# A change to a kernel

A Trainium2 kernel in raw Bass. Each change is traced through the code before it is run; then its result is given, and at the end why.

## The inputs

From the reference program:

~~~python
kernel_name = 'mk_lm_tower_d1_tok_ids512_r4_702f9e'
~~~

The reference program's inputs, by name, type and shape:

~~~text
x: int32 [4, 512]
fside_BS_event_times: float32 [4, 512]
mask_BS_i1_0: int32 [4, 512]
L0_tok_type_emb: float32 [32, 128]
L0_tok_Wq: float32 [4, 4, 128, 128]
L0_tok_bq: float32 [4, 4, 128]
L0_tok_Wk: float32 [4, 4, 128, 128]
L0_tok_bk: float32 [4, 4, 128]
L0_tok_Wv: float32 [4, 4, 128, 128]
L0_tok_bv: float32 [4, 4, 128]
L0_tok_Wo: float32 [4, 4, 128, 128]
L0_tok_bo: float32 [4, 4, 128]
L0_tok_ln_scale: float32 [4, 4, 128]
L0_tok_ln_bias: float32 [4, 4, 128]
L0_tok_final_scale: float32 [128]
L0_tok_final_bias: float32 [128]
L0_ffn_switch_w: float32 [16, 128]
L0_ffn_switch_b: float32 [16]
L0_ffn_expert_w: float32 [16, 128, 128]
L0_ffn_expert_b: float32 [16, 128]
~~~

## The kernel

This version passes the check below. Parts that the changes do not touch are left out, as marked.

~~~python
from contextlib import ExitStack
import numpy as np
import concourse.bass as bass
from concourse import mybir
F32 = mybir.dt.float32
F32R = mybir.dt.float32r
BF16 = mybir.dt.bfloat16
I32 = mybir.dt.int32
U32 = mybir.dt.uint32
ALU = mybir.AluOpType
ACT = mybir.ActivationFunctionType
AX = mybir.AxisListType
P = 128
B, S = 4, 512
NC = S // P
NT = B * NC
H, L, V, E = 4, 4, 32, 16
NG = H * L
NU = NG * B
CAP = int(1.2 * B * S / E)
# ... lines 21 to 23 left out
BIG = 1.5 * 2.0 ** 23
TWO_PI = 2.0 * np.pi
PI1 = 6.28125
# ... lines 27 to 32 stand in the diff
    c = np.zeros((P, C_END), np.float32)
    c[:, C_ID:C_ID + P] = np.eye(P)
    fold = np.eye(P)
# ... lines 36 to 38 left out
    c[:, C_TRI:C_TRI + P] = np.triu(np.ones((P, P)))
# ... lines 40 to 46 left out
def tower(nc, ids, times, mask, type_emb, Wq, bq, Wk, bk, Wv, bv, Wo, bo, ln_scale, ln_bias,
          final_scale, final_bias, switch_w, switch_b, expert_w, expert_b, const, out):
    with ExitStack() as ctx:
        def sb(name, shape, dt=F32):
            return ctx.enter_context(nc.sbuf_tensor(name, shape, dt))
        def sem(name):
            return ctx.enter_context(nc.semaphore(name))
        bank = [ctx.enter_context(nc.psum_tensor(f"bank{i}", [P, 512], F32)) for i in range(8)]
        SC = bank[0:2]
        SA = bank[2:4]
        TB = bank[4]
# ... lines 58 to 64 stand in the diff
        tri = sb("tri", [P, P], BF16)
        ones = sb("ones", [P, P], BF16)
        rows = sb("rows", [P, P])
        cols = sb("cols", [P, P])
        mask_i = sb("mask_i", [P, P], I32)
        mask_b = sb("mask_b", [P, B * S], I32)
        key_mask = sb("key_mask", [P, B, S])
        masked_all = sb("masked_all", [P, B])
# ... lines 73 to 78 left out
        eb_cols = sb("eb_cols", [P, E])
        half = sb("half", [P, NC])
        eps_in = sb("eps_in", [P, NC])
        eps_sum = sb("eps_sum", [P, NC])
# ... lines 83 to 88 left out
        X = sb("X", [P, H, B, S])
# ... lines 90 to 93 left out
        bias3 = sb("bias3", [P, 3])
        w_til = sb("w_til", [P, 3, P])
        g_hi = sb("g_hi", [P, P], F32R)
# ... lines 97 to 105 stand in the diff
        zl = [sb(f"zl{i}", [P, S], F32R) for i in range(4)]
        th = [sb(f"th{i}", [P, S], F32R) for i in range(2)]
        tl = [sb(f"tl{i}", [P, S], F32R) for i in range(2)]
        val = [sb(f"val{i}", [P, NC, P + 1]) for i in range(4)]
        mcol = sb("mcol", [P, NC], BF16)
        prob = [sb(f"prob{i}", [P, S]) for i in range(NC)]
        rsum = sb("rsum", [P, NC])
# ... lines 113 to 119 stand in the diff
        top8 = sb("top8", [P, NT, 8])
        idx8 = sb("idx8", [P, NT, 8], U32)
        route1 = sb("route1", [P, NT, E], BF16)
# ... lines 123 to 132 stand in the diff
        stored = [sem("stored_even"), sem("stored_odd")]
        rows_ready, cols_t, cols_ready, eb_t, eb_ready = map(sem, "rows_ready cols_t cols_ready eb_t eb_ready".split())
        onehot_ready, emb_ready, angle_ready, wave_ready = map(sem, "onehot_ready emb_ready angle_ready wave_ready".split())
        x_ready, x_copied, mask_ready, setup = map(sem, "x_ready x_copied mask_ready setup".split())
        lncol_ready, fold_ready, w1_ready, w1_copied = map(sem, "lncol_ready fold_ready w1_ready w1_copied".split())
        bias3_ready, w_til_ready, w2_ready, w2_copied, w_ready = map(
            sem, "bias3_ready w_til_ready w2_ready w2_copied w_ready".split())
        stats_ready, mv_ready, veps_ready, rstd_ready, z_ready = map(
            sem, "stats_ready mv_ready veps_ready rstd_ready z_ready".split())
        zt_ready, zt_copied, zhi_ready, zlo_ready = map(sem, "zt_ready zt_copied zhi_ready zlo_ready".split())
        v_ready, v_copied, t_ready, th_ready = map(sem, "v_ready v_copied t_ready th_ready".split())
        sa_ready, max_ready, inj_ready, row_ready, tl_ready = map(
# ... lines 145 to 157 stand in the diff
            gg, b = g + (j + ahead) // B, (j + ahead) % B
            if isinstance(gg, int) and not 0 <= gg < NG:
                return None
# ... lines 161 to 166 stand in the diff
        def apart(eng, s, n):
            at_least(eng, s, n)
            if not isinstance(n, int):
                eng.sem_inc(passed, 1)
        def run_steps(step):
            def run(eng):
                for g in (-1, 0):
                    for j in range(B):
                        step(g, j)
                with eng.Fori(1, NG - 1) as g:
                    for j in range(B):
                        step(g, j)
                for j in range(B):
                    step(NG - 1, j)
                step(NG, 0)
            return run
        block = ctx.enter_context(nc.Block())
        @block.sync
        def _(sp):
# ... lines 186 to 216 left out
        def _(pe):
# ... lines 218 to 266 left out
            def values(u):
# ... lines 268 to 270 left out
                for c in range(NC):
                    mm = pe.matmul(XB[:, c * P:(c + 1) * P], zT[b][:, c * P:(c + 1) * P], wvo[:, :],
                                   start=True, stop=True)
                mm.then_inc(v_ready, 1)
            def project(u):
# ... lines 276 to 280 left out
                pe.matmul(TB[:, :], g_lo[:, :], zh[b][:, :], start=False, stop=True).then_inc(t_ready, 1)
            def inject(u):
                g, b, n = u
                at_least(pe, max_ready, NC * (n + 1))
                for c in range(NC):
                    mm = pe.matmul(TB[0:1, c * P:(c + 1) * P], mcol[:, c:c + 1], negident[:, :],
                                   start=False, stop=True, skip_group_check=True)
                mm.then_inc(inj_ready, 1)
            def fold_1(gw, n2):
# ... lines 290 to 293 left out
                for k in range(3):
                    mm = pe.matmul(XB[:, k * P:(k + 1) * P], w_raw[:, k, :], fold_t[:, :], start=True, stop=True)
                mm.then_inc(w1_ready, 1)
            def fold_2(gw):
                at_least(pe, w_til_ready, gw + 1)
# ... lines 299 to 304 stand in the diff
                if now: scores(now, 0)
                if j == 2 and gw is not None: fold_2(gw)
                if last: times_values(last, 2)
# ... lines 308 to 313 stand in the diff
                if now: scores(now, 1)
                if nxt: rough_scores(nxt, 2)
                if j == 1 and gw is not None:
                    at_least(pe, v_copied, gw * B - 1)
                    fold_1(gw, nxt2)
                if nxt: rough_scores(nxt, 3)
                if now: scores(now, 2)
                if nxt2:
# ... lines 322 to 385 stand in the diff
            act.dma_start(ids_b[:, :], ids.rearrange("b s -> (b s)").unsqueeze(0).to_broadcast([V, B * S])).then_inc(ld_const, 16)
            act.dma_start(emb[:, :], type_emb).then_inc(ld_const, 16)
            act.wait_ge(cols_t, 1)
            act.copy(cols[:, :], bank[0][:, 0:P]).then_inc(cols_ready, 1)
            act.wait_ge(eb_t, 1)
            act.copy(eb_cols[:, :], TB[:, 0:E]).then_inc(eb_ready, 1)
            for b in range(B):
                act.wait_ge(angle_ready, b + 1)
                act.activation(wave[:, b, :], wave[:, b, :], ACT.Sin).then_inc(wave_ready, 1)
            def exps(u, kc):
# ... lines 396 to 398 left out
                act.activation(prob[kc][:, :], SC[kc % 2][:, :], ACT.Exp,
                               bias=key_bias[:, b * NC + kc:b * NC + kc + 1]).then_inc(exp_done, 1)
            def step(g, j):
                now, nxt, nxt2 = (unit(g, j, a) for a in (0, 1, 2))
                gw = next_pair(g)
                if now: exps(now, 0)
                if j == 2 and gw is not None:
# ... lines 406 to 411 stand in the diff
                    act.copy(zT[nxt2[1]][:, :], XB[:, :]).then_inc(zt_copied, 1)
                if now: exps(now, 1)
                if j == 1 and gw is not None:
# ... lines 415 to 420 stand in the diff
                if nxt:
                    at_least(act, inj_ready, nxt[2] + 1)
                    act.activation(th[nxt[1] % 2][0:1, :], TB[0:1, :], ACT.Identity,
                                   scale=some_key[0:1, nxt[1]:nxt[1] + 1]).then_inc(row_ready, 1)
                if now: exps(now, 3)
                if nxt2:
# ... lines 427 to 450 stand in the diff
            def then(ins):
# ... lines 452 to 458 stand in the diff
            dve.memset(half[:, :], -0.5)
            dve.memset(eps_in[:, :], EPS)
            dve.memset(eps_sum[:, :], H * H * EPS)
            dve.memset(ones[:, :], 1.0)
            dve.wait_ge(ld_const, 48)
            dve.tensor_scalar(onehot[:, :], ids_b[:, :], K[0:V, C_IOTA + E:C_IOTA + E + 1], None,
# ... lines 465 to 468 left out
            dve.tensor_copy(sw_rows[:, 0:1], sw_b[ROW_SW:ROW_SW + E, :]).then_inc(rows_ready, 1)
            dve.tensor_scalar(rows[ROW_MASK:ROW_MASK + NT, :], mask_i[ROW_MASK:ROW_MASK + NT, :], 0, NEG,
                              ALU.is_equal, ALU.mult).then_inc(rows_ready, 1)
            dve.tensor_copy(tri[:, :], K[:, C_TRI:C_TRI + P])
            dve.tensor_scalar(negident[:, :], ident, -1.0, None, ALU.mult).then_inc(setup, 1)
# ... lines 474 to 497 left out
            dve.tensor_tensor(key_bias[:, :].rearrange("p (b c) -> p b c", b=B),
                              cols[:, ROW_MASK:ROW_MASK + NT].rearrange("p (b c) -> p b c", b=B),
                              some_key[:, :].unsqueeze(2).to_broadcast([P, B, NC]), ALU.mult).then_inc(mask_ready, 1)
            dve.wait_ge(mask_ready, 1)
            def maxima(u, c):
                g, b, n = u
                if c == 0:
                    apart(dve, inj_ready, n)
                apart(dve, sa_ready, NC * n + c + 1)
# ... lines 507 to 520 stand in the diff
                gw = next_pair(g)
                if nxt3 and nxt3[2] is not None and isinstance(nxt3[0], int) and nxt3[0] == 0:
                    b = nxt3[1]
                    dve.wait_ge(wave_ready, b + 1)
                    dve.wait_ge(emb_ready, b + 1)
                    dve.tensor_tensor(X[:, 0, b, :], wave[:, b, :], EMB[b][:, :], ALU.add).then_inc(x_ready, 1)
                    dve.wait_ge(x_ready, b + 1)
                if isinstance(g, int) and g == 0 and j:
                    dve.wait_ge(x_copied, B if j == 3 else j)
                if j == 2 and gw is not None:
                    at_least(dve, w2_copied, 2 * (gw + 1))
                    dve.scalar_tensor_tensor(out=g_lo[:, :], in0=XB[:, 0:P], scalar=float(SCALE), in1=g_hi[:, :].bitcast(F32),
# ... lines 533 to 538 stand in the diff
                    at_least(dve, av_done, NC * (n_ + 1))
# ... lines 540 to 558 stand in the diff
                    dve.scalar_tensor_tensor(out=tl[t][:, :], in0=TB[:, :], scalar=some_key[:, nxt[1]:nxt[1] + 1],
                                             in1=th[t][:, :].bitcast(F32), op0=ALU.mult, op1=ALU.subtract).then_inc(tl_ready, 1)
                if nxt3:
                    at_least(dve, rstd_ready, nxt3[2] + 1)
# ... lines 563 to 656 stand in the diff
                pool.tensor_copy(lncol[:, 0:1], cols[:, bass.ds(ROW_LNS + gw, 1)])
                pool.tensor_copy(lncol[:, 1:2], cols[:, bass.ds(ROW_LNB + gw, 1)]).then_inc(lncol_ready, 1)
                apart(pool, w1_ready, gw)
# ... lines 660 to 707 stand in the diff
        "L0_ffn_expert_b"]
def kernel(**inputs):
# ... lines 710 to 724 left out
~~~

## The check

Each version is built for the chip and then run in the instruction-level simulator with its race detector on. The run must end, and the outputs must be finite and agree with the reference within bounds. A version can fail by a data race, a semaphore race, a deadlock, NaN or inf, wrong values, a read of memory that it has not written, or a refusal by the build. The simulator fills memory that was never written with NaN and refuses most reads of bytes that still belong to an earlier tile. The race detector takes semaphore waits and drains, with what follows from them, as order. Queue order serves between TensorE's matmuls and transposes, except in the row-tile case below; on another engine it does not order a compute instruction's write after an earlier compute instruction's read, whatever the distance. It also counts as data races, when nothing orders them, two engines on one PSUM bank and 32-partition quadrant, reads included; two matmuls from different row tiles of one tiling mode into one bank and quadrant; and two Pool instructions in which different Q7 cores both read or both write the same 16 partitions, the cores being counted from each operand's start partition. A wait on an engine's compute instruction covers its earlier compute instructions. Most reads of SBUF or PSUM bytes last written under another tensor's name are refused, padding included.

## Change 1, to the kernel above

~~~diff
--- before.py
+++ after.py
@@ -27,6 +27,9 @@
 PI2 = float(np.float32(np.round((TWO_PI - PI1) * 2 ** 20) / 2 ** 20))
 PI3 = float(TWO_PI - PI1 - PI2)
 PI_MAX = 3.1415925
+NORMS = [(0, "heads"), (0, "y"), (1, "heads"), (1, "y"), (2, "heads"), (2, "y"), (3, "heads"), (0, "x3"),
+         (3, "y"), (1, "x3"), (2, "x3"), (3, "x3")]
+TURNS = [(0, "y"), (1, "y"), (2, "y"), (0, "x3"), (3, "y"), (1, "x3"), (2, "x3"), (3, "x3")]
 ROW_BQ, ROW_BK, ROW_BV, ROW_LNB, ROW_SW, ROW_LNS, ROW_MASK, ROW_TIME = 0, 16, 32, 48, 64, 80, 96, 112
 C_ID, C_FOLD, C_TRI, C_DIV, C_OFF, C_IOTA, C_END = 0, 128, 256, 384, 512, 640, 657
 def shape_constants():
@@ -58,7 +61,8 @@
         XB = bank[5]
         OB = [t[:, 0:258].rearrange("p (c d) -> p c d", c=2) for t in bank[6:8]]
         EMB = [bank[i] for i in (1, 2, 3, 7)]
-        CUM = bank[2][:, 0:NT * E].rearrange("p (j e) -> p j e", e=E)
+        LOGIT = TB[:, 0:NC * E].rearrange("p (c e) -> p c e", e=E)
+        CUM = TB[:, 0:NC * E].rearrange("p (c e) -> p c e", e=E)
         K = sb("K", [P, C_END])
         ident = K[:, C_ID:C_ID + P]
         negident = sb("negident", [P, P], BF16)
@@ -97,9 +101,9 @@
         g_lo = sb("g_lo", [P, P], F32R)
         wvo = sb("wvo", [P, P])
         stats = sb("stats", [P, NC, 6])
-        mv = sb("mv", [P, NC, 2])
+        mv = [sb(f"mv{i}", [P, NC, 2]) for i in range(2)]
         veps = sb("veps", [P, NC])
-        rstd = sb("rstd", [P, NC])
+        rstd = [sb(f"rstd{i}", [P, NC]) for i in range(2)]
         z = [sb(f"z{i}", [P, NC, P]) for i in range(2)]
         zT = [sb(f"zT{i}", [P, S]) for i in range(4)]
         zh = [sb(f"zh{i}", [P, S], F32R) for i in range(4)]
@@ -113,7 +117,8 @@
         h0 = sb("h0", [P, B, S])
         h1 = sb("h1", [P, NT, P])
         x3 = sb("x3", [P, NT, P])
-        x3T = sb("x3T", [P, B * S])
+        x3_0 = sb("x3_0", [P, NT])
+        square = sb("square", [P, B, NC, P], BF16)
         negsq = sb("negsq", [P, NC])
         logit = sb("logit", [P, NT, E])
         lexp = sb("lexp", [P, NT, E])
@@ -123,10 +128,13 @@
         lsum = sb("lsum", [P, NT])
         rprob = sb("rprob", [P, NT])
         gate = sb("gate", [P, NT, E])
-        kept = sb("kept", [P, NT])
+        group = sb("group", [P, NT, 4])
+        member = sb("member", [P, NT, 4])
         drop = sb("drop", [P, NT])
         ew = sb("ew", [P, E, P])
-        ewT = sb("ewT", [P, E, P])
+        eh = sb("eh", [P, E, P], F32R)
+        el = sb("el", [P, E, P], F32R)
+        xg = [sb(f"xg{i}", [P, 4, P]) for i in range(2)]
         acc = [sb(f"acc{i}", [P, P]) for i in range(2)]
         acc_out = [sb(f"acc_out{i}", [P, P]) for i in range(2)]
         ld_const, ld_rows, ld_mask, ld_tail, ld_w = map(sem, "ld_const ld_rows ld_mask ld_tail ld_w".split())
@@ -145,13 +153,13 @@
             sem, "sa_ready max_ready inj_ready row_ready tl_ready".split())
         sc_ready, exp_done, av_done, rsum_ready, x_updated = map(
             sem, "sc_ready exp_done av_done rsum_ready x_updated".split())
-        ew_sub, ew_folded, ew_turned, ew_ready = map(sem, "ew_sub ew_folded ew_turned ew_ready".split())
-        y_ready, y_turned, y_copied, tail_sc, tail_exp, tail_av = map(
-            sem, "y_ready y_turned y_copied tail_sc tail_exp tail_av".split())
-        x3_ready, x3_turned, x3_copied, logit_ready, lshift_ready, lexp_ready = map(
-            sem, "x3_ready x3_turned x3_copied logit_ready lshift_ready lexp_ready".split())
-        routed, cum_ready, expert_out, expert_used, acc_ready = map(
-            sem, "routed cum_ready expert_out expert_used acc_ready".split())
+        ew_sub, ew_folded, ew_turned, ew_high, ew_ready = map(sem, "ew_sub ew_folded ew_turned ew_high ew_ready".split())
+        summed, y_ready, turned, turned_copied = map(sem, "summed y_ready turned turned_copied".split())
+        tail_sc, tail_exp, tail_av, h1_ready, x3_ready = map(sem, "tail_sc tail_exp tail_av h1_ready x3_ready".split())
+        logit_ready, lshift_ready, lexp_ready, routed, cum_ready, group_ready = map(
+            sem, "logit_ready lshift_ready lexp_ready routed cum_ready group_ready".split())
+        xg_ready, grouped, grouped_high, grouped_ready, expert_out, acc_ready = map(
+            sem, "xg_ready grouped grouped_high grouped_ready expert_out acc_ready".split())
         chain = sem("chain")
         passed = sem("passed")
         def unit(g, j, ahead):
@@ -161,6 +169,8 @@
             return gg, b, gg * B + b
         def next_pair(g):
             return None if isinstance(g, int) and g + 1 >= NG else g + 1
+        def last_pair(g):
+            return isinstance(g, int) and g == NG - 1
         def at_least(eng, s, n):
             if not isinstance(n, int) or n > 0:
                 eng.wait_ge(s, n)
@@ -299,6 +309,13 @@
                 at_least(pe, v_copied, gw * B - 1)
                 pe.matmul(XB[:, 0:P], w_til[:, 0, :], w_til[:, 1, :], start=True, stop=True)
                 pe.matmul(XB[:, P:2 * P], w_til[:, 2, :], w_raw[:, 3, :], start=True, stop=True).then_inc(w2_ready, 1)
+            def turn_experts(q):
+                pe.wait_ge(ew_folded, 4)
+                if q:
+                    pe.wait_ge(ew_ready, q)
+                for k in range(4):
+                    mm = pe.transpose(XB[:, k * P:(k + 1) * P], ew[:, 4 * q + k, :], ident)
+                mm.then_inc(ew_turned, 1)
             def step(g, j):
                 last, now, nxt, nxt2 = (unit(g, j, a) for a in (-1, 0, 1, 2))
                 gw = next_pair(g)
@@ -308,6 +325,7 @@
                 if nxt: rough_scores(nxt, 0)
                 if j == 2 and gw is not None:
                     at_least(pe, w_ready, gw + 1)
+                if last_pair(g) and j >= 2: turn_experts(2 * j - 4)
                 if nxt2: turn_z(nxt2)
                 if nxt: rough_scores(nxt, 1)
                 if last: times_values(last, 3)
@@ -322,64 +340,108 @@
                     if j == 1 and gw is not None:
                         at_least(pe, w1_copied, g + 2)
                     values(nxt2)
+                if last_pair(g) and j >= 2: turn_experts(2 * j - 3)
                 if nxt: inject(nxt)
                 if now: times_values(now, 0)
                 if now: scores(now, 3)
                 if now: times_values(now, 1)
                 if nxt2: project(nxt2)
             run_steps(step)(pe)
-            pe.wait_ge(ew_folded, 1)
-            for q in range(4):
-                if q >= 2:
-                    pe.wait_ge(ew_ready, q - 1)
-                for k in range(4):
-                    mm = pe.transpose(SA[q % 2][:, k * P:(k + 1) * P], ew[:, 4 * q + k, :], ident)
-                mm.then_inc(ew_turned, 1)
+            def turn_rows(b, what):
+                i = TURNS.index((b, what))
+                if i == 0:
+                    pe.wait_ge(ew_ready, 4)
+                pe.wait_ge(*((y_ready, b + 1) if what == "y" else (x3_ready, b + 1)))
+                if i:
+                    pe.wait_ge(turned_copied, i)
+                for c in range(NC):
+                    mm = pe.transpose(XB[:, c * P:(c + 1) * P], val[b][:, c, 0:P] if what == "y" else x3[:, b * NC + c, :], ident)
+                mm.then_inc(turned, 1)
             def tail_values(b, kc):
                 pe.wait_ge(tail_exp, NC * b + kc + 1)
-                for c in range(NC):
-                    mm = pe.matmul(OB[c // 2][:, c % 2, :], prob[kc][:, c * P:(c + 1) * P], val[0][:, kc, :],
+                if b and kc == 0:
+                    pe.wait_ge(h1_ready, b)
+                for c in range(NC):
+                    mm = pe.matmul(OB[c // 2][:, c % 2, :], prob[kc][:, c * P:(c + 1) * P], val[b][:, kc, :],
                                    start=(kc == 0 and c % 2 == 0), stop=(kc == NC - 1), skip_group_check=True)
-                if kc == NC - 1:
-                    mm.then_inc(tail_av, 1)
-            for b in range(B):
-                pe.wait_ge(y_ready, b + 1)
-                for c in range(NC):
-                    mm = pe.transpose(XB[:, c * P:(c + 1) * P], z[0][:, c, :], ident)
-                mm.then_inc(y_turned, 1)
-                for c in range(NC):
-                    mm = pe.transpose(TB[:, c * P:(c + 1) * P], z[1][:, c, :], ident)
-                mm.then_inc(y_turned, 1)
-                pe.wait_ge(y_copied, 2 * b + 2)
-                for kc in range(NC):
-                    if kc >= 2:
-                        pe.wait_ge(tail_exp, NC * b + kc - 1)
-                    pe.matmul(SC[kc % 2][:, :], zT[0][:, kc * P:(kc + 1) * P], zT[1][:, :],
-                              start=True, stop=True).then_inc(tail_sc, 1)
-                    if kc:
-                        tail_values(b, kc - 1)
-                tail_values(b, NC - 1)
-                pe.wait_ge(x3_ready, b + 1)
-                for c in range(NC):
-                    mm = pe.transpose(XB[:, c * P:(c + 1) * P], z[0][:, c, :], ident)
-                mm.then_inc(x3_turned, 1)
-                pe.wait_ge(x3_copied, b + 1)
-                for c in range(NC):
-                    mm = pe.matmul(bank[3][:, c * E:(c + 1) * E], x3T[:, (b * NC + c) * P:(b * NC + c + 1) * P],
-                                   cols[:, ROW_SW:ROW_SW + E], start=True, stop=True)
+                mm.then_inc(tail_av, 1)
+            def tail_scores(b, kc):
+                if kc == 0:
+                    pe.wait_ge(turned_copied, TURNS.index((b, "y")) + 1)
+                if NC * b + kc >= 2:
+                    pe.wait_ge(tail_exp, NC * b + kc - 1)
+                pe.matmul(SC[kc % 2][:, :], ones[:, :], square[:, b, :, :], start=True, stop=False)
+                pe.matmul(SC[kc % 2][:, :], zT[b][:, kc * P:(kc + 1) * P], zT[b][:, :],
+                          start=False, stop=True).then_inc(tail_sc, 1)
+            def attend(b):
+                tail_scores(b, 0)
+                tail_scores(b, 1)
+                if b == 2: logits(0)
+                tail_values(b, 0)
+                tail_scores(b, 2)
+                tail_values(b, 1)
+                tail_scores(b, 3)
+                if b < B - 1: turn_rows(b + 1, "y")
+                if b == 3: logits(1)
+                tail_values(b, 2)
+                tail_values(b, 3)
+            def logits(b):
+                pe.wait_ge(turned_copied, TURNS.index((b, "x3")) + 1)
+                if b:
+                    pe.wait_ge(group_ready, b)
+                for c in range(NC):
+                    mm = pe.matmul(LOGIT[:, c, :], zT[b][:, c * P:(c + 1) * P], cols[:, ROW_SW:ROW_SW + E],
+                                   start=True, stop=True)
                 mm.then_inc(logit_ready, 1)
-            pe.wait_ge(routed, B)
-            pe.matmul(CUM, tri[:, :], route1[:, :, :], start=True, stop=True)
-            for i in range(NT - 1):
-                mm = pe.matmul(CUM[:, i + 1:NT, :], ones[:, :],
-                               route1[:, i:i + 1, :].to_broadcast([P, NT - 1 - i, E]),
-                               start=False, stop=True, skip_group_check=True)
-            mm.then_inc(cum_ready, 1)
+            def count_routes(b):
+                pe.wait_ge(routed, b + 1)
+                pe.matmul(CUM, tri[:, :], route1[:, b * NC:(b + 1) * NC, :], start=True, stop=True)
+                for i in range((b + 1) * NC - 1):
+                    c = max(i + 1 - b * NC, 0)
+                    mm = pe.matmul(CUM[:, c:NC, :], ones[:, :], route1[:, i:i + 1, :].to_broadcast([P, NC - c, E]),
+                                   start=False, stop=True, skip_group_check=True)
+                mm.then_inc(cum_ready, 1)
+            def turn_groups(j):
+                if j < NT:
+                    pe.wait_ge(xg_ready, j + 1)
+                    if j >= 2:
+                        pe.wait_ge(grouped_ready, j - 1)
+                    for a in range(4):
+                        mm = pe.transpose(SA[j % 2][:, a * P:(a + 1) * P], xg[j % 2][:, a, :], ident)
+                    mm.then_inc(grouped, 1)
+            def experts(j):
+                pe.wait_ge(grouped_ready, j + 1)
+                if j < 2:
+                    pe.wait_ge(tail_exp, NC * B)
+                else:
+                    pe.wait_ge(acc_ready, j - 1)
+                o = SC[j % 2][:, :]
+                for a in range(4):
+                    js, es = slice(a * P, (a + 1) * P), slice(4 * a, 4 * a + 4)
+                    pe.matmul(o, th[j % 2][:, js], eh[:, es, :], start=(a == 0), stop=False)
+                    pe.matmul(o, th[j % 2][:, js], el[:, es, :], start=False, stop=False)
+                    mm = pe.matmul(o, tl[j % 2][:, js], eh[:, es, :], start=False, stop=(a == 3))
+                mm.then_inc(expert_out, 1)
+            turn_rows(0, "y")
+            attend(0)
+            attend(1)
+            turn_rows(0, "x3")
+            attend(2)
+            turn_rows(1, "x3")
+            count_routes(0)
+            attend(3)
+            turn_rows(2, "x3")
+            count_routes(1)
+            turn_groups(0)
             for j in range(NT):
-                for q in range(4):
-                    at_least(pe, expert_used, 4 * j + q - 1)
-                    pe.matmul(SC[q % 2][:, :], x3T[:, j * P:(j + 1) * P],
-                              ewT[:, 4 * q:4 * q + 4, :], start=True, stop=True).then_inc(expert_out, 1)
+                turn_groups(j + 1)
+                experts(j)
+                if j == 1: logits(2)
+                if j == 3:
+                    turn_rows(3, "x3")
+                    count_routes(2)
+                if j == 5: logits(3)
+                if j == 6: count_routes(3)
         @block.scalar
         def _(act):
             act.dma_start(K[:, :], const).then_inc(ld_const, 16)
@@ -406,6 +468,7 @@
                     at_least(act, w2_ready, gw + 1)
                     act.activation(g_hi[:, :], XB[:, 0:P], ACT.Identity, scale=float(SCALE)).then_inc(w2_copied, 1)
                     act.copy(wvo[:, :], XB[:, P:2 * P]).then_inc(w2_copied, 1)
+                if last_pair(g) and j >= 2: experts_high(2 * j - 4)
                 if nxt2:
                     at_least(act, zt_ready, nxt2[2] + 1)
                     act.copy(zh[nxt2[1]][:, :], XB[:, :]).then_inc(zhi_ready, 1)
@@ -415,6 +478,7 @@
                     at_least(act, w1_ready, gw + 1)
                     act.copy(w_til[:, :, :], XB[:, 0:3 * P].rearrange("p (k d) -> p k d", k=3)).then_inc(w1_copied, 1)
                 if now: exps(now, 2)
+                if last_pair(g) and j >= 2: experts_high(2 * j - 3)
                 if nxt2:
                     at_least(act, v_ready, nxt2[2] + 1)
                     act.copy(val[nxt2[1]][:, :, 0:P], XB[:, :].rearrange("p (c d) -> p c d", c=NC)).then_inc(v_copied, 1)
@@ -427,24 +491,53 @@
                     at_least(act, t_ready, nxt2[2] + 1)
                     act.activation(th[nxt2[1] % 2][:, :], TB[:, :], ACT.Identity,
                                    scale=some_key[:, nxt2[1]:nxt2[1] + 1]).then_inc(th_ready, 1)
+            def experts_high(q):
+                act.wait_ge(ew_turned, q + 1)
+                act.copy(eh[:, 4 * q:4 * q + 4, :], XB[:, :].rearrange("p (k d) -> p k d", k=4)).then_inc(ew_high, 1)
             act.wait_ge(mask_ready, 1)
             run_steps(step)(act)
-            for q in range(4):
-                act.wait_ge(ew_turned, q + 1)
-                act.copy(ewT[:, 4 * q:4 * q + 4, :], SA[q % 2][:, :].rearrange("p (k d) -> p k d", k=4)).then_inc(ew_ready, 1)
-            for b in range(B):
-                act.wait_ge(y_turned, 2 * b + 1)
-                act.copy(zT[0][:, :], XB[:, :]).then_inc(y_copied, 1)
-                act.wait_ge(y_turned, 2 * b + 2)
-                act.copy(zT[1][:, :], TB[:, :]).then_inc(y_copied, 1)
+            def turned_copy(b, i):
+                act.wait_ge(turned, i + 1)
+                act.copy(zT[b][:, :], XB[:, :]).then_inc(turned_copied, 1)
+            def attention_exps(b):
                 for kc in range(NC):
                     act.wait_ge(tail_sc, NC * b + kc + 1)
+                    if b:
+                        act.wait_ge(tail_av, NC * (b - 1) + kc + 1)
                     act.activation(prob[kc][:, :], SC[kc % 2][:, :], ACT.Exp).then_inc(tail_exp, 1)
-                act.wait_ge(x3_turned, b + 1)
-                act.copy(x3T[:, b * S:(b + 1) * S], XB[:, :]).then_inc(x3_copied, 1)
+                    if kc == 2 and b < B - 1:
+                        turned_copy(b + 1, TURNS.index((b + 1, "y")))
+            def route_exps(b):
+                js = slice(b * NC, (b + 1) * NC)
                 act.wait_ge(lshift_ready, b + 1)
-                js = slice(b * NC, (b + 1) * NC)
                 act.activation(lexp[:, js, :], lexp[:, js, :], ACT.Exp).then_inc(lexp_ready, 1)
+            def group_rows(j):
+                if j < NT:
+                    act.wait_ge(group_ready, j // NC + 1)
+                    for a in range(4):
+                        ins = act.activation(xg[j % 2][:, a, :], x3[:, j, :], ACT.Identity, scale=group[:, j, a:a + 1])
+                    ins.then_inc(xg_ready, 1)
+            turned_copy(0, 0)
+            attention_exps(0)
+            attention_exps(1)
+            turned_copy(0, TURNS.index((0, "x3")))
+            attention_exps(2)
+            route_exps(0)
+            turned_copy(1, TURNS.index((1, "x3")))
+            attention_exps(3)
+            route_exps(1)
+            turned_copy(2, TURNS.index((2, "x3")))
+            group_rows(0)
+            group_rows(1)
+            for j in range(NT):
+                act.wait_ge(grouped, j + 1)
+                if j >= 2:
+                    act.wait_ge(expert_out, j - 1)
+                act.copy(th[j % 2][:, :], SA[j % 2][:, :]).then_inc(grouped_high, 1)
+                group_rows(j + 2)
+                if j == 2: route_exps(2)
+                if j == 4: turned_copy(3, TURNS.index((3, "x3")))
+                if j == 6: route_exps(3)
         @block.vector
         def _(dve):
             count = [0]
@@ -452,7 +545,7 @@
                 count[0] += 1
                 ins.then_inc(chain, 1)
                 dve.wait_ge(chain, count[0])
-            for t in z:
+            for t in z + [x3]:
                 dve.memset(t[:, :, 0:1], 1.0)
             for t in val:
                 dve.memset(t[:, :, P:P + 1], 1.0)
@@ -507,14 +600,14 @@
                 sa = SA[c % 2][:, :]
                 dve.tensor_tensor_reduce(out=sa, in0=sa, in1=key_mask[:, b, :], scale=1.0, scalar=-3e38,
                                          op0=ALU.add, op1=ALU.max, accum_out=mcol[:, c:c + 1]).then_inc(max_ready, 1)
-            def row_stats(x, n):
+            def row_stats(x, n, i):
                 for c in range(NC):
                     ins = dve.bn_stats(stats[:, c, :], x[:, c * P:(c + 1) * P])
                 ins.then_inc(stats_ready, 1)
-                apart(dve, rstd_ready, n)
+                apart(dve, rstd_ready, n - 1)
                 apart(dve, stats_ready, n + 1)
                 for c in range(NC):
-                    ins = dve.bn_aggr(mv[:, c, :], stats[:, c, :])
+                    ins = dve.bn_aggr(mv[i][:, c, :], stats[:, c, :])
                 ins.then_inc(mv_ready, 1)
             def step(g, j):
                 last, now, nxt, nxt2, nxt3 = (unit(g, j, a) for a in (-1, 0, 1, 2, 3))
@@ -533,6 +626,7 @@
                                              op0=ALU.mult, op1=ALU.subtract)
                     dve.tensor_tensor(wvo[0:1, :], wvo[0:1, :], bo_row[:, :], ALU.add).then_inc(w_ready, 1)
                 if nxt: maxima(nxt, 0)
+                if last_pair(g) and j >= 2: experts_low(2 * j - 4)
                 if nxt: maxima(nxt, 1)
                 if last:
                     g_, b_, n_ = last
@@ -540,19 +634,22 @@
                     dve.reciprocal(rsum[:, 0:2], OB[0][:, :, P])
                     dve.reciprocal(rsum[:, 2:4], OB[1][:, :, P]).then_inc(rsum_ready, 1)
                     at_least(dve, rsum_ready, n_ + 1)
+                    if last_pair(g_):
+                        dve.wait_ge(summed, (H - 1) * (b_ + 1))
                     for c in range(NC):
-                        xs = X[:, g_ % H, b_, c * P:(c + 1) * P]
+                        xs = h0[:, b_, c * P:(c + 1) * P] if last_pair(g_) else X[:, g_ % H, b_, c * P:(c + 1) * P]
                         ins = dve.scalar_tensor_tensor(out=xs, in0=OB[c // 2][:, c % 2, 0:P], scalar=rsum[:, c:c + 1],
                                                        in1=xs, op0=ALU.mult, op1=ALU.add)
                     ins.then_inc(x_updated, 1)
                 if nxt: maxima(nxt, 2)
                 if nxt: maxima(nxt, 3)
+                if last_pair(g) and j >= 2: experts_low(2 * j - 3)
                 if nxt2:
                     at_least(dve, zt_copied, nxt2[2] + 1)
                     dve.tensor_tensor(zl[nxt2[1]][:, :], zT[nxt2[1]][:, :], zh[nxt2[1]][:, :].bitcast(F32),
                                       ALU.subtract).then_inc(zlo_ready, 1)
                 if nxt3:
-                    row_stats(X[:, nxt3[0] % H, nxt3[1], :], nxt3[2])
+                    row_stats(X[:, nxt3[0] % H, nxt3[1], :], nxt3[2], nxt3[1] % 2)
                 if nxt:
                     at_least(dve, row_ready, nxt[2] + 1)
                     t = nxt[1] % 2
@@ -563,94 +660,150 @@
                     at_least(dve, zt_ready, nxt3[2] - 1)
                     for c in range(NC):
                         ins = dve.tensor_scalar(z[nxt3[1] % 2][:, c, 1:P], X[:, nxt3[0] % H, nxt3[1], c * P + 1:(c + 1) * P],
-                                                mv[:, c, 0:1], rstd[:, c:c + 1], ALU.subtract, ALU.mult)
+                                                mv[nxt3[1] % 2][:, c, 0:1], rstd[nxt3[1] % 2][:, c:c + 1],
+                                                ALU.subtract, ALU.mult)
                     ins.then_inc(z_ready, 1)
-            run_steps(step)(dve)
-            ln = [NU]
-            def tail_stats(x):
-                row_stats(x, ln[0])
-                ln[0] += 1
-                dve.wait_ge(rstd_ready, ln[0])
-            def normalised(out_, x, c):
-                return dve.tensor_scalar(out_, x, mv[:, c, 0:1], rstd[:, c:c + 1], ALU.subtract, ALU.mult)
-            dve.wait_ge(x_updated, NU)
-            dve.wait_ge(ld_tail, 64)
-            for b in range(B):
-                hb = h0[:, b, :]
-                h3 = hb.rearrange("p (c d) -> p c d", c=NC)
-                js = slice(b * NC, (b + 1) * NC)
-                then(dve.tensor_tensor(hb, X[:, 0, b, :], X[:, 1, b, :], ALU.add))
-                then(dve.tensor_tensor(hb, hb, X[:, 2, b, :], ALU.add))
-                then(dve.tensor_tensor(hb, hb, X[:, 3, b, :], ALU.add))
-                tail_stats(hb)
-                for c in range(NC):
-                    ins = normalised(h3[:, c, :], h3[:, c, :], c)
+                if last_pair(g) and j == 1:
+                    heads_norm(0)
+                if last_pair(g) and j == 2:
+                    encoder_output(0)
+                    attention_input(0)
+                if last_pair(g) and j == 3:
+                    heads_norm(1)
+                    encoder_output(1)
+                    attention_input(1)
+            def experts_low(q):
+                dve.wait_ge(ew_high, q + 1)
+                dve.tensor_tensor(el[:, 4 * q:4 * q + 4, :], XB[:, :].rearrange("p (k d) -> p k d", k=4),
+                                  eh[:, 4 * q:4 * q + 4, :].bitcast(F32), ALU.subtract).then_inc(ew_ready, 1)
+            def stats_of(b, what, x):
+                i = NORMS.index((b, what))
+                row_stats(x, NU + i, i % 2)
+            def factors(b, what):
+                i = NORMS.index((b, what))
+                dve.wait_ge(rstd_ready, NU + i + 1)
+                return mv[i % 2][:, :, 0], mv[i % 2][:, :, 1], rstd[i % 2]
+            def normalised(out_, x, mean, factor, c):
+                return dve.tensor_scalar(out_, x, mean[:, c:c + 1], factor[:, c:c + 1], ALU.subtract, ALU.mult)
+            def heads_norm(b):
+                dve.wait_ge(x_updated, NU - B + b + 1)
+                stats_of(b, "heads", h0[:, b, :])
+            def encoder_output(b):
+                h3 = h0[:, b, :].rearrange("p (c d) -> p c d", c=NC)
+                dve.wait_ge(ld_tail, 64)
+                mean, _, factor = factors(b, "heads")
+                for c in range(NC):
+                    ins = normalised(h3[:, c, :], h3[:, c, :], mean, factor, c)
                 then(ins)
                 then(dve.tensor_tensor(h3, h3, fin_s[:, :].unsqueeze(1).to_broadcast([P, NC, P]), ALU.mult))
                 then(dve.tensor_tensor(h3, h3, fin_b[:, :].unsqueeze(1).to_broadcast([P, NC, P]), ALU.add))
-                tail_stats(hb)
-                for c in range(NC):
-                    ins = normalised(val[0][:, c, 0:P], h3[:, c, :], c)
-                then(ins)
-                then(dve.tensor_tensor(negsq[:, :], mv[:, :, 1], rstd[:, :], ALU.mult))
-                then(dve.tensor_tensor(negsq[:, :], negsq[:, :], rstd[:, :], ALU.mult))
-                dve.tensor_scalar(z[1][:, :, 0], negsq[:, :], -float(P), None, ALU.mult)
-                dve.tensor_copy(z[0][:, :, 1:P], val[0][:, :, 1:P])
-                for c in range(NC):
-                    ins = dve.tensor_scalar(z[1][:, c, 1:P], val[0][:, c, 1:P], val[0][:, c, 0:1], None, ALU.subtract)
-                ins.then_inc(y_ready, 1)
-                dve.wait_ge(tail_av, b + 1)
+                stats_of(b, "y", h0[:, b, :])
+            def attention_input(b):
+                h3 = h0[:, b, :].rearrange("p (c d) -> p c d", c=NC)
+                mean, variance, factor = factors(b, "y")
+                then(dve.tensor_tensor(negsq[:, :], variance, factor[:, :], ALU.mult))
+                then(dve.scalar_tensor_tensor(out=negsq[:, :], in0=negsq[:, :], scalar=-float(P), in1=factor[:, :],
+                                              op0=ALU.mult, op1=ALU.mult))
+                for c in range(NC):
+                    normalised(val[b][:, c, 0:P], h3[:, c, :], mean, factor, c)
+                dve.tensor_tensor(square[:, b, :, :], ident.unsqueeze(1).to_broadcast([P, NC, P]),
+                                  negsq[:, :].unsqueeze(2).to_broadcast([P, NC, P]), ALU.mult).then_inc(y_ready, 1)
+            run_steps(step)(dve)
+            def attended(b):
+                dve.wait_ge(tail_av, NC * (b + 1))
                 dve.reciprocal(rsum[:, 0:2], OB[0][:, :, P])
                 then(dve.reciprocal(rsum[:, 2:4], OB[1][:, :, P]))
                 for c in range(NC):
                     ins = dve.scalar_tensor_tensor(out=h1[:, b * NC + c, :], in0=OB[c // 2][:, c % 2, 0:P], scalar=rsum[:, c:c + 1],
-                                                   in1=h3[:, c, :], op0=ALU.mult, op1=ALU.add)
-                then(ins)
-                tail_stats(h1[:, js, :].rearrange("p c d -> p (c d)"))
-                for c in range(NC):
-                    ins = normalised(x3[:, b * NC + c, :], h1[:, b * NC + c, :], c)
-                then(ins)
-                dve.tensor_copy(z[0][:, :, 1:P], x3[:, js, 1:P]).then_inc(x3_ready, 1)
+                                                   in1=h0[:, b, c * P:(c + 1) * P], op0=ALU.mult, op1=ALU.add)
+                ins.then_inc(h1_ready, 1)
+                dve.wait_ge(h1_ready, b + 1)
+                stats_of(b, "x3", h1[:, b * NC:(b + 1) * NC, :].rearrange("p c d -> p (c d)"))
+            def experts_input(b):
+                js = slice(b * NC, (b + 1) * NC)
+                mean, _, factor = factors(b, "x3")
+                for c in range(NC):
+                    j = b * NC + c
+                    normalised(x3[:, j, 1:P], h1[:, j, 1:P], mean, factor, c)
+                then(dve.tensor_tensor(x3_0[:, js], h1[:, js, 0], mean, ALU.subtract))
+                dve.tensor_tensor(x3_0[:, js], x3_0[:, js], factor[:, :], ALU.mult).then_inc(x3_ready, 1)
+            def route(b):
+                js = slice(b * NC, (b + 1) * NC)
                 dve.wait_ge(logit_ready, b + 1)
-                then(dve.tensor_copy(logit[:, js, :], bank[3][:, 0:NC * E].rearrange("p (c e) -> p c e", e=E)))
+                then(dve.tensor_copy(logit[:, js, :], LOGIT))
                 for c in range(NC):
                     ins = dve.max(top8[:, b * NC + c, :], logit[:, b * NC + c, :])
-                then(ins)
-                for c in range(NC):
-                    ins = dve.max_index(idx8[:, b * NC + c, :], top8[:, b * NC + c, :], logit[:, b * NC + c, :])
                 then(ins)
                 dve.tensor_tensor(lexp[:, js, :], logit[:, js, :], top8[:, js, 0:1].to_broadcast([P, NC, E]),
                                   ALU.subtract).then_inc(lshift_ready, 1)
+                for c in range(NC):
+                    ins = dve.max_index(idx8[:, b * NC + c, :], top8[:, b * NC + c, :], logit[:, b * NC + c, :])
+                then(ins)
                 dve.tensor_tensor(route1[:, js, :], K[:, C_IOTA:C_IOTA + E].unsqueeze(1).to_broadcast([P, NC, E]),
                                   idx8[:, js, 0:1].to_broadcast([P, NC, E]), ALU.is_equal).then_inc(routed, 1)
+            def choose(b):
+                js = slice(b * NC, (b + 1) * NC)
                 dve.wait_ge(lexp_ready, b + 1)
-                then(dve.tensor_reduce(lsum[:, js], lexp[:, js, :], AX.X, ALU.add))
+                dve.tensor_reduce(lsum[:, js], lexp[:, js, :], AX.X, ALU.add)
+                dve.wait_ge(cum_ready, b + 1)
+                then(dve.scalar_tensor_tensor(out=gate[:, js, :], in0=CUM, scalar=float(CAP) + 0.5, in1=route1[:, js, :],
+                                              op0=ALU.is_le, op1=ALU.mult))
+                dve.tensor_reduce(group[:, js, :], gate[:, js, :].rearrange("p c (a i) -> p c a i", i=4), AX.X,
+                                  ALU.add).then_inc(group_ready, 1)
+                dve.tensor_reduce(member[:, js, :], gate[:, js, :].rearrange("p c (a i) -> p c i a", i=4), AX.X, ALU.add)
                 then(dve.reciprocal(rprob[:, js], lsum[:, js]))
-            dve.wait_ge(cum_ready, 1)
-            dve.wait_ge(routed, B)
-            then(dve.scalar_tensor_tensor(out=gate[:, :, :], in0=CUM, scalar=float(CAP) + 0.5, in1=route1[:, :, :],
-                                          op0=ALU.is_le, op1=ALU.mult))
-            then(dve.tensor_reduce(kept[:, :], gate[:, :, :], AX.X, ALU.add))
-            then(dve.tensor_scalar(drop[:, :], kept[:, :], -1.0, 1.0, ALU.mult, ALU.add))
-            then(dve.tensor_tensor(drop[:, :], drop[:, :], rprob[:, :], ALU.mult))
-            then(dve.tensor_tensor(gate[:, :, :], gate[:, :, :], rprob[:, :].unsqueeze(2).to_broadcast([P, NT, E]), ALU.mult))
-            for j in range(NT):
+                dve.wait_ge(group_ready, b + 1)
+                dve.tensor_reduce(drop[:, js], group[:, js, :], AX.X, ALU.add)
+                then(dve.tensor_tensor(member[:, js, :], member[:, js, :], rprob[:, js].unsqueeze(2).to_broadcast([P, NC, 4]),
+                                       ALU.mult))
+                then(dve.tensor_scalar(drop[:, js], drop[:, js], -1.0, 1.0, ALU.mult, ALU.add))
+                then(dve.tensor_tensor(drop[:, js], drop[:, js], rprob[:, js], ALU.mult))
+                then(dve.scalar_tensor_tensor(out=x3_0[:, js], in0=x3_0[:, js], scalar=-1.0, in1=drop[:, js],
+                                              op0=ALU.add, op1=ALU.mult))
+                then(dve.tensor_tensor(h1[:, js, 0], h1[:, js, 0], x3_0[:, js], ALU.add))
+            def grouped_low(j):
+                dve.wait_ge(grouped_high, j + 1)
+                dve.tensor_tensor(tl[j % 2][:, :], SA[j % 2][:, :], th[j % 2][:, :].bitcast(F32),
+                                  ALU.subtract).then_inc(grouped_ready, 1)
+            def add_experts(j):
                 a = acc[j % 2][:, :]
+                then(dve.scalar_tensor_tensor(out=a, in0=x3[:, j, :], scalar=drop[:, j:j + 1], in1=h1[:, j, :],
+                                              op0=ALU.mult, op1=ALU.add))
+                dve.wait_ge(expert_out, j + 1)
                 if j >= 2:
                     dve.wait_ge(stored[j % 2], 16 * (j // 2))
-                then(dve.scalar_tensor_tensor(out=a, in0=x3[:, j, :], scalar=drop[:, j:j + 1], in1=h1[:, j, :],
-                                              op0=ALU.mult, op1=ALU.add))
-                for q in range(4):
-                    dve.wait_ge(expert_out, 4 * j + q + 1)
-                    for k in range(4):
-                        ins = dve.scalar_tensor_tensor(out=a, in0=SC[q % 2][:, k * P:(k + 1) * P],
-                                                       scalar=gate[:, j, 4 * q + k:4 * q + k + 1], in1=a,
-                                                       op0=ALU.mult, op1=ALU.add)
-                        if k < 3:
-                            then(ins)
-                    ins.then_inc(expert_used, 1)
-                    dve.wait_ge(expert_used, 4 * j + q + 1)
-                dve.tensor_copy(acc_out[j % 2][:, :], a).then_inc(acc_ready, 1)
+                for i in range(4):
+                    ins = dve.scalar_tensor_tensor(out=a if i < 3 else acc_out[j % 2][:, :], in0=SC[j % 2][:, i * P:(i + 1) * P],
+                                                   scalar=member[:, j, i:i + 1], in1=a, op0=ALU.mult, op1=ALU.add)
+                    if i < 3:
+                        then(ins)
+                ins.then_inc(acc_ready, 1)
+            heads_norm(2)
+            encoder_output(2)
+            attention_input(2)
+            heads_norm(3)
+            attended(0)
+            encoder_output(3)
+            experts_input(0)
+            attention_input(3)
+            attended(1)
+            experts_input(1)
+            route(0)
+            attended(2)
+            experts_input(2)
+            choose(0)
+            route(1)
+            attended(3)
+            choose(1)
+            experts_input(3)
+            route(2)
+            for j in range(NT):
+                grouped_low(j)
+                if j == 2: choose(2)
+                if j == 5: route(3)
+                if j == 7: choose(3)
+                if j: add_experts(j - 1)
+            add_experts(NT - 1)
         @block.gpsimd
         def _(pool):
             def fold_matrix(gw):
@@ -660,48 +813,58 @@
                 apart(pool, lncol_ready, gw + 1)
                 pool.tensor_scalar(fold_t[:, 1:P], K[:, C_FOLD + 1:C_FOLD + P], lncol[:, 0:1], None, ALU.mult)
                 pool.tensor_copy(fold_t[:, 0:1], lncol[:, 1:2]).then_inc(fold_ready, 1)
-            def normaliser(n, eps):
+            def normaliser(n, i, eps):
                 at_least(pool, mv_ready, n + 1)
-                pool.tensor_tensor(veps[:, :], mv[:, :, 1], eps[:, :], ALU.add).then_inc(veps_ready, 1)
+                pool.tensor_tensor(veps[:, :], mv[i][:, :, 1], eps[:, :], ALU.add).then_inc(veps_ready, 1)
                 at_least(pool, veps_ready, n + 1)
-                at_least(pool, z_ready, n)
-                pool.tensor_tensor(rstd[:, :], veps[:, :], half[:, :], ALU.pow).then_inc(rstd_ready, 1)
+                at_least(pool, z_ready, n - 1)
+                pool.tensor_tensor(rstd[i][:, :], veps[:, :], half[:, :], ALU.pow).then_inc(rstd_ready, 1)
+            def head_sums(b):
+                pool.wait_ge(x_updated, (NG - 2) * B + b + 1)
+                for h in range(1, H):
+                    pool.tensor_tensor(h0[:, b, :], X[:, 0, b, :] if h == 1 else h0[:, b, :], X[:, h, b, :],
+                                       ALU.add).then_inc(summed, 1)
+                    if h < H - 1:
+                        pool.wait_ge(summed, (H - 1) * b + h)
             def step(g, j):
                 now, nxt2, nxt3 = (unit(g, j, a) for a in (0, 2, 3))
                 gw = next_pair(g)
                 if j == 0 and gw is not None:
                     fold_matrix(gw)
+                if j == 1 and gw is not None:
+                    pool.tensor_copy(bias3[:, :], cols[:, 0:3 * NG].rearrange("p (k g) -> p g k", k=3)[:, bass.ds(gw, 1), :]
+                                     .rearrange("p o k -> p (o k)")).then_inc(bias3_ready, 1)
+                    at_least(pool, bias3_ready, gw + 1)
+                    at_least(pool, w1_copied, gw + 1)
+                    pool.tensor_tensor(w_til[:, :, 0], w_til[:, :, 0], bias3[:, :], ALU.add).then_inc(w_til_ready, 1)
+                if last_pair(g):
+                    head_sums(j)
                 if nxt3:
-                    normaliser(nxt3[2], eps_in)
+                    normaliser(nxt3[2], nxt3[1] % 2, eps_in)
                 if isinstance(g, int) and nxt3 and nxt3[0] == 0:
                     b = nxt3[1]
                     pool.wait_ge(x_ready, b + 1)
                     for h in range(1, H):
                         ins = pool.tensor_copy(X[:, h, b, :], X[:, 0, b, :])
                     ins.then_inc(x_copied, 1)
-                if j == 1 and gw is not None:
-                    pool.tensor_copy(bias3[:, :], cols[:, 0:3 * NG].rearrange("p (k g) -> p g k", k=3)[:, bass.ds(gw, 1), :]
-                                     .rearrange("p o k -> p (o k)")).then_inc(bias3_ready, 1)
-                    at_least(pool, bias3_ready, gw + 1)
-                    at_least(pool, w1_copied, gw + 1)
-                    pool.tensor_tensor(w_til[:, :, 0], w_til[:, :, 0], bias3[:, :], ALU.add).then_inc(w_til_ready, 1)
-                if isinstance(g, int) and g == 0 and j == 2:
-                    pool.wait_ge(ld_tail, 64)
-                    pool.wait_ge(eb_ready, 1)
-                    pool.tensor_tensor(ew[:, :, 1:P], ew[:, :, 1:P], ew[:, :, 0:1].to_broadcast([P, E, P - 1]),
+                if isinstance(g, int) and g == 0:
+                    q = slice(4 * j, 4 * j + 4)
+                    if j == 0:
+                        pool.wait_ge(ld_tail, 64)
+                        pool.wait_ge(eb_ready, 1)
+                    pool.tensor_tensor(ew[:, q, 1:P], ew[:, q, 1:P], ew[:, q, 0:1].to_broadcast([P, 4, P - 1]),
                                        ALU.subtract).then_inc(ew_sub, 1)
-                    pool.wait_ge(ew_sub, 1)
-                    pool.tensor_copy(ew[:, :, 0], eb_cols[:, :]).then_inc(ew_folded, 1)
+                    pool.wait_ge(ew_sub, j + 1)
+                    pool.tensor_copy(ew[:, q, 0], eb_cols[:, q]).then_inc(ew_folded, 1)
             pool.wait_ge(setup, 1)
             pool.wait_ge(cols_ready, 1)
             run_steps(step)(pool)
-            for b in range(B):
-                for i, eps in enumerate((eps_sum, eps_in, eps_in)):
-                    n = NU + 3 * b + i
-                    pool.wait_ge(mv_ready, n + 1)
-                    pool.tensor_tensor(veps[:, :], mv[:, :, 1], eps[:, :], ALU.add).then_inc(veps_ready, 1)
-                    pool.wait_ge(veps_ready, n + 1)
-                    pool.tensor_tensor(rstd[:, :], veps[:, :], half[:, :], ALU.pow).then_inc(rstd_ready, 1)
+            for n, (b, what) in enumerate(NORMS, NU):
+                pool.wait_ge(mv_ready, n + 1)
+                pool.tensor_tensor(veps[:, :], mv[n % 2][:, :, 1], (eps_sum if what == "heads" else eps_in)[:, :],
+                                   ALU.add).then_inc(veps_ready, 1)
+                pool.wait_ge(veps_ready, n + 1)
+                pool.tensor_tensor(rstd[n % 2][:, :], veps[:, :], half[:, :], ALU.pow).then_inc(rstd_ready, 1)
 _INS = ["x", "fside_BS_event_times", "mask_BS_i1_0", "L0_tok_type_emb", "L0_tok_Wq", "L0_tok_bq", "L0_tok_Wk",
         "L0_tok_bk", "L0_tok_Wv", "L0_tok_bv", "L0_tok_Wo", "L0_tok_bo", "L0_tok_ln_scale", "L0_tok_ln_bias",
         "L0_tok_final_scale", "L0_tok_final_bias", "L0_ffn_switch_w", "L0_ffn_switch_b", "L0_ffn_expert_w",
~~~

### Trace

1. Inventory, in the diff's order.
- NORMS (12 entries) and TURNS (8 entries) are added.
- LOGIT and CUM both become TB[:, 0:64].
- `mv` and `rstd` become pairs. x3T, kept and ewT go; x3_0, square, group, member, eh, el and xg come.
- The tail semaphores are renamed, and `last_pair` is added.
- PE: turn_experts inside pair 15 through XB; the tail is split into turn_rows, attend, logits, count_routes, turn_groups and experts.
- ACT: experts_high, turned_copy, attention_exps, route_exps, group_rows.
- DVE: row_stats takes a slot and waits rstd_ready n-1; experts_low; norms inside the last steps; a new tail order.
- Pool: head_sums, ew in four quarters, and a 12-entry normaliser loop.

2. XB under turn_experts. At g=15, j=2, q=0 PE waits only `ew_folded` 4. XB last held values(unit 63), from step (15,1), which ACT reads in the copy to `val`. Is that read ordered? ACT issues the `row_ready` activation for unit 62 after that copy. DVE waits row_ready before its `tl_ready`. The scores of unit 62 use that tl, but their wait is in left-out lines. With it, the copy is covered. q=1..3 wait ew_ready q, and DVE's subtraction itself waited `ew_high`, so both readers are done.

3. Progress at steps (15,2) and (15,3). DVE: maxima 0, then experts_low(0) needing ew_high 1. ACT gives that after exps(now, 0), on ew_turned 1. PE issues turn_experts(0) after rough_scores(nxt, 0), with no wait on DVE's later work. The second quarter pairs the same way, before inject. No cycle.

4. head_sums. `wait_ge(x_updated, (NG - 2) * B + b + 1)` is 57 for b=0, which is unit 56 (pair 14, b=0) updated. The sums use `summed` waits 1 and 2, and DVE waits summed 3*(b+1) before adding the last pair into h0. Closed by that wait.

5. Slots of mv and rstd. n=64 uses mv[0], last used by n=62. `apart(dve, rstd_ready, n - 1)` gives 63, so Pool has finished 62. DVE's own read in z(62) is covered by the stats_ready wait that follows it. The DVE call order gives heads 0, y 0, heads 1, y 1, heads 2, y 2, heads 3, x3 0, y 3, x3 1, x3 2, x3 3. That matches NORMS.

6. `veps` stays single while the wait was loosened. Pool's pow for n reads veps, and the add for n+1 writes it after `wait_ge(mv_ready, ...)`. Has DVE seen the earlier pow? In the main loop it waits rstd_ready n+1 after each row_stats, so yes. In the tail, n=70 (heads 3) is followed by attended(0) with n=71. There DVE's only rstd wait is 70, while pow(70) gives 71. attended(0)'s tail_av 4 rests on y_ready 1 and 2, not on that pow. So the veps write at n=71 is not ordered after pow(70)'s read except by Pool's queue. The same shape occurs at n=72. This is a possible race under the check's rule; kept for the weighing.

7. PE and ACT turn order. PE turns 0y, 1y, 2y, 0x3, 3y, 1x3, 2x3, 3x3. ACT's copies come in the same order. Each PE turn i waits turned_copied i, so XB is free. Overwriting zT[0] with x3 waits `turned` 4, which follows PE's scores of batch 0. Closed.

8. TB shared by LOGIT and CUM. logits(b) waits group_ready b, raised after choose(b-1) read CUM. count_routes(b) waits routed b+1, after route(b) copied LOGIT. Count for b=1: i runs 0..6; i=0..3 gives c=0, i=4 gives c=1, i=6 gives c=3. The prefix is right.

9. Expert arithmetic. xg masks x3 by group a; the matmuls sum a=0..3 into columns i*P for expert 4a+i; member[i] sums gate over a. Column 0 of x3 holds 1.0 by the new memset, and `(x3_0 - 1) * drop` added to h1 restores the dropped token's column 0. Values agree on paper.

10. SC, SA and acc reuse. turn_groups(j) waits grouped_ready j-1; experts(j) waits acc_ready j-1 for its SC bank. acc[j%2] is rewritten two calls later, after an intervening chain wait that covers the last read; acc_out waits stored[j % 2]. All ordered.

11. The tail's waits, laid side by side. DVE order: attended(0), encoder_output(3), experts_input(0), attention_input(3), attended(1), experts_input(1), route(0), attended(2), experts_input(2), choose(0), route(1), attended(3), choose(1), experts_input(3), route(2), then the loop whose first act is grouped_low(0).
- route(0) needs logit_ready 1: logits(0) is in attend(2), before its values, so it runs.
- choose(0) needs cum_ready 1: count_routes(0) follows turn_rows(1,"x3"), needing x3_ready 2, already given.
- route(1) needs logits(1), in attend(3), which waits group_ready 1 from choose(0). Given.
- choose(1) needs count_routes(1), after turn_rows(2,"x3") with x3_ready 3. Given.

12. Can route(2) proceed? It opens with `dve.wait_ge(logit_ready, b + 1)`, value 3. logits increments logit_ready once per call. Calls 1 and 2 are in attend; the third is `if j == 1: logits(2)`, issued by PE after experts(0) and experts(1). experts(0) opens with `pe.wait_ge(grouped_ready, j + 1)`, value 1. The only increment of grouped_ready is in grouped_low, and grouped_low(0) stands after route(2) in DVE's stream. So DVE waits on logit_ready 3 from PE, and PE waits on grouped_ready 1 from DVE. The Trainium skill's architecture page gives each engine its own instruction stream, synchronised only by semaphores; neither stream can pass its wait.

13. Could another engine break the cycle? ACT raises grouped_high 1 after its first th copy, but grouped_ready comes only from DVE. ACT itself then does group_rows(2), needing group_ready 1, and stalls at grouped 3. Nothing else increments logit_ready. By contrast route(3) sits at DVE j=5, after grouped_low(5), and PE's logits(3) follows experts(5), which needs just that grouped_ready 6; that pair closes properly. choose(2) at j=2 and route_exps(2) at ACT j=2 also fit a route done inside the loop, but route(2) stands before it.

14. Weighing. The cycle of step 12 holds for every timing: logit_ready stays at 2 and grouped_ready at 0, so the outputs are never stored. The veps overlap of step 6 is earlier in the program and is the main rival, but it concerns one Pool instruction behind another with a long DVE chain between them. The certain fault ranks first, so a run that cannot end is the forecast.

Verdict before the run: it deadlocks (chance of passing: 3 in 100).

### Result

The version failed with a data race.

~~~text
PsumBankConflict: PSUM bank conflict (core 0): PE WRITE(bank6) and the earlier DVE READ(bank6) both use PSUM bank 6, partitions 0-31, and nothing orders them: the earlier instruction is DVE instruction #1942 and engine PE is only synchronized with DVE instructions through #1912.
Prior Instruction I-3344 : DVE Reciprocal wait:S[av_done]>=256 out=[dt.float32@rsum_set:[[4, 128], [1, 2]]] in=[dt.float32@bank6_set+128:[[512, 128], [129, 2]]] 
Current Instruction I-1172 :  PE Matmult wait:S[tail_exp]>=1 out=[dt.float32@bank6_set:[[512, 128], [1, 129]]] in=[dt.float32@val0_set:[[516, 128], [1, 129]], dt.float32@prob0_set:[[512, 128], [1, 128]]] start_tensor_calc=True stop_tensor_calc=False tile_size=(128, 128) tile_position=(0, 0) 
~~~

## Trying a fix

The message sets PE's first matmul of `tail_values(0, 0)` (wait tail_exp>=1), writing bank6, against DVE #1942, unit 63's `reciprocal` of OB[0] (wait av_done>=256); PE knows DVE only through #1912. The change raises y_ready 1 inside step (15,2), so turning, scoring and exponentials can precede step (16,0), where DVE reads OB for unit 63. The new guard `if b and kc == 0` skips b=0. PE needs x_updated NU, raised after the last read of both OB banks; waiting there leaves earlier overlap intact. Other unordered places: step 6's veps writes at n=71 and 72 need rstd_ready n. Step 12's cycle needs `route(2)` after `grouped_low(1)`. `choose(2)` at j=2 likewise waits cum_ready 3, issued behind `experts(3)`, which needs grouped_ready 4; it belongs at j=3.

~~~diff
--- before.py
+++ after.py
@@ -360,6 +360,6 @@
             def tail_values(b, kc):
                 pe.wait_ge(tail_exp, NC * b + kc + 1)
-                if b and kc == 0:
-                    pe.wait_ge(h1_ready, b)
+                if kc == 0:
+                    pe.wait_ge(*((h1_ready, b) if b else (x_updated, NU)))
                 for c in range(NC):
                     mm = pe.matmul(OB[c // 2][:, c % 2, :], prob[kc][:, c * P:(c + 1) * P], val[b][:, kc, :],
@@ -797,8 +797,8 @@
             choose(1)
             experts_input(3)
-            route(2)
             for j in range(NT):
                 grouped_low(j)
-                if j == 2: choose(2)
+                if j == 1: route(2)
+                if j == 3: choose(2)
                 if j == 5: route(3)
                 if j == 7: choose(3)
@@ -861,4 +861,5 @@
             run_steps(step)(pool)
             for n, (b, what) in enumerate(NORMS, NU):
+                pool.wait_ge(rstd_ready, n)
                 pool.wait_ge(mv_ready, n + 1)
                 pool.tensor_tensor(veps[:, :], mv[n % 2][:, :, 1], (eps_sum if what == "heads" else eps_in)[:, :],
~~~

x_updated reaches 64 without any tail matmul, so PE's wait cannot form a cycle and orders both OB banks. Pool's wait for rstd_ready n covers the previous pow. `route(2)` follows grouped_ready 2, and `choose(2)` follows grouped_ready 4; `logits(3)` and `group_rows(8)` still receive group_ready 3 in time. The remaining risk is the tail, which the first run never reached: another unordered reuse, or values outside the bounds. Chance of passing: 77 in 100.

The patched version passed the check.

The pass confirms the patch as a whole, not on a chip; no run tested a hunk alone. It cures the fault. Pool's wait also holds the tail's other adds behind the previous pow, where code already ordered them; the matmul keeps its early turning and scoring, and `route(2)` gives up its place before the loop. The forecast's tail "which the first run never reached" is false: that run stopped on a tail matmul, `tail_values(0, 0)`.

## Why change 1 failed

The stated check wants an order between two engines on one bank and quadrant. Before the change, each tail `y_ready` followed `dve.wait_ge(x_updated, NU)`, so PE's wait on it covered unit 63's reads. A chip could be harmed too: the Trainium skill's PSUM page says such overlap raises `PSUM_COLLISION` and returns wrong data, and the matmul could overwrite sums not yet read. Not run on a chip.

The trace in hindsight. Step 10's own claims hold on the code, but it stopped short: it took "SC, SA and acc reuse" and called it "All ordered", and no step asked who last read OB. In `tail_values` at b = 0 the one wait is `tail_exp`, and its chain leads back to a `y_ready` raised before unit 63 is reduced.

Step 14 then ranked the later deadlock over anything met earlier.

Step 12's cycle stands on the code, though no run reached it. Step 13 is false about `choose(2)`: at DVE j = 2 only 3 increments of grouped_ready exist, one short of what `experts(3)` needs, so that is a second cycle. The patched version has neither: `route(2)` runs at j == 1 and `choose(2)` at j == 3.

Step 6's `veps` race at n = 71 and 72 also holds on the code, though no run showed it; the patched version closes it with Pool's wait on `rstd_ready`.

To carry over. When a change raises a phase's starting semaphore earlier or removes a drain wait such as `x_updated` NU, check the first write to every buffer and PSUM bank of the new phase against the last accesses of the old one, first iteration included.
